# Finer-grained tail of the output stage: the last node block's final matmuls, residual adds and stores, spread over two DMA issuers

A Trainium2 kernel in raw Bass, reviewed for correctness before it was run.

## The reference

~~~python
import numpy as np
import jax
import jax.numpy as jnp
def _softmax(x, axis=-1):
    return jax.nn.softmax(x, axis=axis)
def _gelu(x):
    return jax.nn.gelu(x, approximate=True)
def _silu(x):
    return jax.nn.silu(x)
def _sigmoid(x):
    return jax.nn.sigmoid(x)
def _layernorm(x, axis=-1, eps=1e-05):
    m = jnp.mean(x, axis=axis, keepdims=True)
    v = jnp.var(x, axis=axis, keepdims=True)
    return (x - m) / jnp.sqrt(v + eps)
def _scatter_add(tgt, idx, src, axis=0):
    return tgt.at[idx].add(src)
def _segment_sum(src, seg, n):
    return jax.ops.segment_sum(src, seg, n)
kernel_name = 'mk_adj_preln_d2_adj_r2_8ea906'
def setup_inputs(seed: int=0):
    np.random.seed(seed)
    _w = jnp.asarray
    def _rec_inputs():
        import jax
        import jax.numpy as jnp
        _gk = jax.random.key(seed)
        x = -0.0002928 + 1 * jax.random.normal(jax.random.fold_in(_gk, 1), (2048, 256), jnp.float32)
        _w = (1.0 + jnp.arange(2048, dtype=jnp.float32)) ** (-0.5)
        _w = _w / _w.mean()
        _pij = jnp.clip(0.00195312 * _w[:, None] * _w[None, :], 0.0, 1.0)
        _a = jax.random.uniform(jax.random.fold_in(_gk, 2), (2048, 2048)) < _pij
        adj = _a.astype(jnp.int32)
        return (x, adj)
    x, adj = _rec_inputs()
    def _L0_gnn_setup():
        import jax, jax.numpy as jnp
        import numpy as np
        N, D_IN, D_OUT = (4096, 256, 256)
        key = jax.random.key(seed)
        ks = jax.random.split(key, 8)
        scale_in = 1.0 / np.sqrt(D_IN)
        scale_cat = 1.0 / np.sqrt(2 * D_OUT)
        return {'x': jax.random.normal(ks[0], (N, D_IN), dtype=jnp.float32), 'adj': jax.random.randint(ks[1], (N, N), 0, 2, dtype=jnp.int32), 'W_self': jax.random.uniform(ks[2], (D_IN, D_OUT), jnp.float32, -scale_in, scale_in), 'b_self': jax.random.uniform(ks[3], (D_OUT,), jnp.float32, -scale_in, scale_in), 'W_nb': jax.random.uniform(ks[4], (D_IN, D_OUT), jnp.float32, -scale_in, scale_in), 'b_nb': jax.random.uniform(ks[5], (D_OUT,), jnp.float32, -scale_in, scale_in), 'W_comb': jax.random.uniform(ks[6], (2 * D_OUT, D_OUT), jnp.float32, -scale_cat, scale_cat), 'b_comb': jax.random.uniform(ks[7], (D_OUT,), jnp.float32, -scale_cat, scale_cat)}
    _L0_gnn_all = _L0_gnn_setup()
    _L0_gnn_in = {k: v for k, v in _L0_gnn_all.items() if k in ('W_self', 'b_self', 'W_nb', 'b_nb', 'W_comb', 'b_comb')}
    del _L0_gnn_all
    def _L1_gnn_setup():
        import jax, jax.numpy as jnp
        import numpy as np
        N = 2048
        STATE_DIM = 256
        OUTPUT_DIM = 256
        N_STEPS = 5
        W_STD = 0.02
        def _lin_params(key, out_dim, in_dim):
            W = jax.random.normal(key, (out_dim, in_dim), dtype=jnp.float32) * W_STD
            b = jnp.zeros((out_dim,), dtype=jnp.float32)
            return (W, b)
        key = jax.random.key(seed)
        ks = jax.random.split(key, 10)
        prop_state = jax.random.normal(ks[0], (N, STATE_DIM), dtype=jnp.float32)
        A = jax.random.randint(ks[1], (N, N), 0, 2, dtype=jnp.int64)
        in_W, in_b = _lin_params(ks[2], STATE_DIM, STATE_DIM)
        out_W, out_b = _lin_params(ks[3], STATE_DIM, STATE_DIM)
        r_W, r_b = _lin_params(ks[4], STATE_DIM, 3 * STATE_DIM)
        z_W, z_b = _lin_params(ks[5], STATE_DIM, 3 * STATE_DIM)
        h_W, h_b = _lin_params(ks[6], STATE_DIM, 3 * STATE_DIM)
        o1_W, o1_b = _lin_params(ks[7], STATE_DIM, STATE_DIM)
        o2_W, o2_b = _lin_params(ks[8], OUTPUT_DIM, STATE_DIM)
        return {'prop_state': prop_state, 'A': A, 'in_W': in_W, 'in_b': in_b, 'out_W': out_W, 'out_b': out_b, 'r_W': r_W, 'r_b': r_b, 'z_W': z_W, 'z_b': z_b, 'h_W': h_W, 'h_b': h_b, 'o1_W': o1_W, 'o1_b': o1_b, 'o2_W': o2_W, 'o2_b': o2_b}
    _L1_gnn_all = _L1_gnn_setup()
    _L1_gnn_in = {k: v for k, v in _L1_gnn_all.items() if k in ('in_W', 'in_b', 'out_W', 'out_b', 'r_W', 'r_b', 'z_W', 'z_b', 'h_W', 'h_b', 'o1_W', 'o1_b', 'o2_W', 'o2_b')}
    del _L1_gnn_all
    return {'x': x, 'adj': adj, 'L0_gnn_W_self': _L0_gnn_in['W_self'], 'L0_gnn_b_self': _L0_gnn_in['b_self'], 'L0_gnn_W_nb': _L0_gnn_in['W_nb'], 'L0_gnn_b_nb': _L0_gnn_in['b_nb'], 'L0_gnn_W_comb': _L0_gnn_in['W_comb'], 'L0_gnn_b_comb': _L0_gnn_in['b_comb'], 'L1_gnn_in_W': _L1_gnn_in['in_W'], 'L1_gnn_in_b': _L1_gnn_in['in_b'], 'L1_gnn_out_W': _L1_gnn_in['out_W'], 'L1_gnn_out_b': _L1_gnn_in['out_b'], 'L1_gnn_r_W': _L1_gnn_in['r_W'], 'L1_gnn_r_b': _L1_gnn_in['r_b'], 'L1_gnn_z_W': _L1_gnn_in['z_W'], 'L1_gnn_z_b': _L1_gnn_in['z_b'], 'L1_gnn_h_W': _L1_gnn_in['h_W'], 'L1_gnn_h_b': _L1_gnn_in['h_b'], 'L1_gnn_o1_W': _L1_gnn_in['o1_W'], 'L1_gnn_o1_b': _L1_gnn_in['o1_b'], 'L1_gnn_o2_W': _L1_gnn_in['o2_W'], 'L1_gnn_o2_b': _L1_gnn_in['o2_b']}
def reference(x, adj, L0_gnn_W_self, L0_gnn_b_self, L0_gnn_W_nb, L0_gnn_b_nb, L0_gnn_W_comb, L0_gnn_b_comb, L1_gnn_in_W, L1_gnn_in_b, L1_gnn_out_W, L1_gnn_out_b, L1_gnn_r_W, L1_gnn_r_b, L1_gnn_z_W, L1_gnn_z_b, L1_gnn_h_W, L1_gnn_h_b, L1_gnn_o1_W, L1_gnn_o1_b, L1_gnn_o2_W, L1_gnn_o2_b):
    import jax
    import jax.numpy as jnp
    def _L0_gnn_ref(x, adj, W_self, b_self, W_nb, b_nb, W_comb, b_comb):
        import jax, jax.numpy as jnp
        import numpy as np
        N, D_IN, D_OUT = (4096, 256, 256)
        mask = (adj > 0).astype(x.dtype)
        deg = jnp.sum(mask, axis=1, keepdims=True)
        agg = mask @ x / jnp.maximum(deg, 1.0)
        self_f = x @ W_self + b_self
        nb_f = agg @ W_nb + b_nb
        combined = jnp.concatenate([self_f, nb_f], axis=-1)
        out = combined @ W_comb + b_comb
        return jax.nn.relu(out)
    def _L1_gnn_ref(prop_state, A, in_W, in_b, out_W, out_b, r_W, r_b, z_W, z_b, h_W, h_b, o1_W, o1_b, o2_W, o2_b):
        import jax, jax.numpy as jnp
        import numpy as np
        N = 2048
        STATE_DIM = 256
        OUTPUT_DIM = 256
        N_STEPS = 5
        W_STD = 0.02
        def _lin_params(key, out_dim, in_dim):
            W = jax.random.normal(key, (out_dim, in_dim), dtype=jnp.float32) * W_STD
            b = jnp.zeros((out_dim,), dtype=jnp.float32)
            return (W, b)
        Af = A.astype(prop_state.dtype)
        AfT = Af.T
        state = prop_state
        for _ in range(N_STEPS):
            s_in = state @ in_W.T + in_b
            s_out = state @ out_W.T + out_b
            a_in = Af @ s_in
            a_out = AfT @ s_out
            a = jnp.concatenate([a_in, a_out, state], axis=-1)
            r = jax.nn.sigmoid(a @ r_W.T + r_b)
            z = jax.nn.sigmoid(a @ z_W.T + z_b)
            joined = jnp.concatenate([a_in, a_out, r * state], axis=-1)
            h_hat = jnp.tanh(joined @ h_W.T + h_b)
            state = (1.0 - z) * state + z * h_hat
        out = jnp.tanh(state @ o1_W.T + o1_b) @ o2_W.T + o2_b
        return out
    h = jnp.maximum(_layernorm(x, axis=-1), 0.0)
    x = x + _L0_gnn_ref(h, adj, L0_gnn_W_self, L0_gnn_b_self, L0_gnn_W_nb, L0_gnn_b_nb, L0_gnn_W_comb, L0_gnn_b_comb)
    h = jnp.maximum(_layernorm(x, axis=-1), 0.0)
    x = x + _L1_gnn_ref(h, adj, L1_gnn_in_W, L1_gnn_in_b, L1_gnn_out_W, L1_gnn_out_b, L1_gnn_r_W, L1_gnn_r_b, L1_gnn_z_W, L1_gnn_z_b, L1_gnn_h_W, L1_gnn_h_b, L1_gnn_o1_W, L1_gnn_o1_b, L1_gnn_o2_W, L1_gnn_o2_b)
    return x
_drawn_inputs = setup_inputs
def setup_inputs(seed=0):
    import zlib
    import numpy as np
    out = dict(_drawn_inputs(seed))
    spreads = {'L1_gnn_in_b': (0.0, 0.479),
     'L1_gnn_out_b': (0.0, 0.464),
     'L1_gnn_r_b': (0.0, 0.8),
     'L1_gnn_z_b': (0.0, 0.8),
     'L1_gnn_h_b': (0.0, 0.781),
     'L1_gnn_o1_b': (0.0, 0.1),
     'L1_gnn_o2_b': (0.0, 0.1)}
    factors = {'L0_gnn_b_self': 6.031,
     'L0_gnn_b_nb': 5.329,
     'L0_gnn_b_comb': 3.171,
     'L1_gnn_in_W': 4.72,
     'L1_gnn_out_W': 4.379,
     'L1_gnn_r_W': 8.0,
     'L1_gnn_z_W': 8.0}
    for name, (base, spread) in spreads.items():
        noise = np.random.default_rng([zlib.crc32(name.encode()), seed]).standard_normal(out[name].shape)
        drawn = base * np.exp(spread * noise) if base else spread * noise
        out[name] = jnp.asarray(drawn.astype(out[name].dtype))
    for name, factor in factors.items():
        out[name] = (out[name] * factor).astype(out[name].dtype)
    return out
~~~

## The kernel before

This version passed the check below.

Parts that the change does not touch are left out, as marked.

~~~python
import concourse.bass as bass
from concourse import mybir
from contextlib import ExitStack
FP32 = mybir.dt.float32
FP16 = mybir.dt.float16
BF16 = mybir.dt.bfloat16
INT32 = mybir.dt.int32
ALU = mybir.AluOpType
ACT = mybir.ActivationFunctionType
P = 128
N = 2048
D = 256
NT = N // P
FT = D // P
NB = 4
BN = N // NB
BT = BN // P
GATES = 3 * D
KG = 6
STEPS = 5
HALF = NT // 2
M1, M2, M3, M4, M5, M6, M7 = range(7)
PLAIN = (M1, M6, M5, M2, M7, M3, M4)
EARLY = (M1, M2, M6, M5, M7, M3, M4)
LATE = (M1, M5, M2, M6, M3, M7, M4)
GATE = (M1, M5, M6, M2, M7, M3, M4)
FIRST = -2
LOADS = (M1, M6, M5, M2, M7, M3, M4)
SLOTS = 6
PARTS, AT_U2, AT_U3 = 9, 3, 9
ORDER = (0, 2, 1, 3)
LEAVES = ("L11", "L22", "L12", "L21")
SCALE = 2.0 ** 11
EPS = 1e-5
RING = 3
LEAD = 3
C_ID, C_ONE, C_END = 0, P, 2 * P
STAGE_AT = [8, 13, 14]
H2_BANKS = [6, 6, 6, 4]
H2_AT = 12
HIGH_AT = [1, 4, 8]
LOW_AT = [2, 5, 9]
TURN_AT = [4, 7, 10, 12]
WARM = 10
def graph_net(nc, x, adj, w_in, w_out, wg_t, w0_t, w_comb, w_o, cols, b_comb, o2_b, consts, out):
    ctx = ExitStack()
    with ctx:
        def sb(name, shape, dt):
            return ctx.enter_context(nc.sbuf_tensor(name, shape, dt))
        def sem(name):
            return ctx.enter_context(nc.semaphore(name))
        fused_d = nc.dram_tensor("fused_d", [P, 4, GATES], FP32, kind="Internal").ap()
        x1_d = nc.dram_tensor("x1_d", [P, NT, D], FP32, kind="Internal").ap()
        quad_d = nc.dram_tensor("quad_d", [2, 2, 7, P, HALF, BN], FP16, kind="Internal").ap()
        KB = 1024
# ... lines 56 to 60 left out
        A = at("A", 0, [P, NB, NT, BN], FP16)
        AT = at("AT", 64 * KB, [P, NB, NT, BN], FP16)
        SN = at("SN", 128 * KB, [P, NT, 2, D], FP16)
        work = at("work", 144 * KB, [P, 16384], mybir.dt.uint8)
        WG = at("WG", 160 * KB, [P, KG, GATES], FP32)
        ST = at("ST", 178 * KB, [P, FT, N], FP32)
        H = at("H", 194 * KB, [P, FT, BN], FP32)
        DR = at("DR", 198 * KB, [P, N], FP16)
# ... lines 69 to 72 left out
        LF = at("LF", 32 * KB, [P, 7, HALF, 2, P], FP16)
# ... lines 74 to 83 left out
        XS = at("XS", 152 * KB, [P, 4, BN], FP32)
# ... lines 85 to 91 left out
        first_XS = at("first_XS", 120 * KB, [P, 4, BN], FP32)
        x1o = at("x1o", 96 * KB, [P, NT, D], FP32)
        res = at("res", 112 * KB, [P, NT, D], FP32)
        TT = at("TT", 0, [P, 2, 2, BN], FP32)
        wo = at("wo", 8 * KB, [P, 2, 2 * D], FP32)
# ... lines 97 to 136 left out
        bank = [ctx.enter_context(nc.psum_tensor(f"bank{i}", [P, 512], FP32)) for i in range(8)]
        gate_bank = bank[4:8]
        ld_c, ld_w0, ld_o = sem("ld_c"), sem("ld_w0"), sem("ld_o")
        ld_w = [sem(f"ld_w_{w}") for w in ("in", "out")]
        ld_x = [sem(f"ld_x{i}") for i in range(2)]
        ld_ring = [sem(f"ld_ring{i}") for i in range(RING)]
        st_fused, st_x1, st_out = sem("st_fused"), sem("st_x1"), sem("st_out")
        id16_ready = sem("id16_ready")
        left_ready = sem("left_ready")
        fused_ready = sem("fused_ready")
        fused_out = sem("fused_out")
        w12_out = sem("w12_out")
        setup_done = sem("setup_done")
        w12_sum, gsum, gcol_out = sem("w12_sum"), sem("gsum"), sem("gcol_out")
        warm = sem("warm")
        var_ready, sqrt_ready = sem("var_ready"), sem("sqrt_ready")
        h_ready = sem("h_ready")
        h_hi, h_lo = sem("h_hi"), sem("h_lo")
        hT_ready, hT_act, hT_dve = sem("hT_ready"), sem("hT_act"), sem("hT_dve")
        conv = sem("conv")
        tr_ready = sem("tr_ready")
        at_act, at_dve = sem("at_act"), sem("at_dve")
        mask_ready, mask_used = sem("mask_ready"), sem("mask_used")
        agg_act, agg_dve = sem("agg_act"), sem("agg_dve")
        rdeg_ready = sem("rdeg_ready")
        dense_ready, x1_ready = sem("dense_ready"), sem("x1_ready")
        h2_ready, h2T_ready = sem("h2_ready"), sem("h2T_ready")
        s_act, s_dve = sem("s_act"), sem("s_dve")
        sn_hi, sn_lo = sem("sn_hi"), sem("sn_lo")
        diag_ready = sem("diag_ready")
        deg_ready, deg_out = sem("deg_ready"), sem("deg_out")
        agg_done = sem("agg_done")
        pq_act, pq_dve = sem("pq_act"), sem("pq_dve")
        quads_out, sums_out = sem("quads_out"), [sem(f"sums_out{i}") for i in range(5)]
        quad_sum = sem("quad_sum")
        ld_slot = [sem(f"ld_slot{i}") for i in range(SLOTS)]
        ld_w7, w7_ready = sem("ld_w7"), sem("w7_ready")
        prod_ready = sem("prod_ready")
        prod_act, prod_dve = sem("prod_act"), sem("prod_dve")
        x_ready = sem("x_ready")
        part_ready, part_act, part_dve = sem("part_ready"), sem("part_act"), sem("part_dve")
        value_ready, squashed = sem("value_ready"), sem("squashed")
        rs2_ready, kept_ready = sem("rs2_ready"), sem("kept_ready")
        own_ready, reset_ready = sem("own_ready"), sem("reset_ready")
        late_sum = sem("late_sum")
        moved, node_ready = sem("moved"), sem("node_ready")
        leaf_ready, leaf_act, leaf_sum = sem("leaf_ready"), sem("leaf_act"), sem("leaf_sum")
        leaf_hi, leaf_lo = sem("leaf_hi"), sem("leaf_lo")
        o1_ready, o1_act, o2_ready, o2_dve = sem("o1_ready"), sem("o1_act"), sem("o2_ready"), sem("o2_dve")
        dve_chain = sem("dve_chain")
        block = ctx.enter_context(nc.Block())
        def quad(m, c, half):
            return m[:, c, :, :].rearrange("p (u h q) n -> p u h (q n)", u=2, h=2)[:, :, half, :]
        def half_banks(g):
            return bank[4 * (g % 2):4 * (g % 2) + 4]
        def x_of(n):
            return (X11, X12, X21, X22) if n >= 0 else first_X[n - FIRST]
        def xt_of(n):
            return (XT2, XT3, XT4) if n >= 0 else first_XT[n - FIRST]
        def xs_of(n):
            return XS if n >= 0 else first_XS
        def rt_of(n):
            return (RT2 if n >= 0 else first_RT2), RT3, RT4
        def bufs_of(n):
            return gate_buf if n >= 0 else first_gate
        def gate_place(n, j, op):
            return (LATE if n == FIRST + 1 and j == 0 else GATE).index(op)
        def place(n, x, op):
            return (EARLY if n % 2 == 0 and x == 0 else PLAIN).index(op)
        def act_place(n, x, what):
            return (("m1", "c11", "m5") if n % 2 == 0 and x == 0 else ("m1", "m5", "c11")).index(what)
        def leaf_tiles(p):
            return [(f, BT * (2 * p + h) + q) for f in range(2) for h in range(2) for q in range(BT)]
        @block.sync
        def _(sp):
            x_v = x.rearrange("(t p) d -> p t d", p=P)
            for w, w_half in enumerate((w_in, w_out)):
                sp.dma_start(ioR[:, w], w_half.rearrange("(j p) f -> p j f", p=P)).then_inc(ld_w[w], 16)
                sp.dma_start(wgR[w],
                             wg_t[w * D:w * D + D, :].rearrange("(k p) n -> p k n", p=P)).then_inc(ld_w[w], 16)
            for h in range(2):
                sp.dma_start(xs[:, 8 * h:8 * h + 8, :], x_v[:, 8 * h:8 * h + 8, :]).then_inc(ld_x[h], 16)
            sp.dma_start(w0R, w0_t.rearrange("(j p) n -> p j n", p=P)).then_inc(ld_w0, 16)
            sp.dma_start(wcR, w_comb.rearrange("(j p) n -> p j n", p=P)).then_inc(ld_w0, 16)
            adj_v = adj.rearrange("(b h r p) (c w) -> b c h p r w", b=NB, h=2, r=2, p=P, c=4)
            for k in range(2 * 4 * NB):
                b, c, h = k // 8, k // 2 % 4, k % 2
                if k >= RING:
                    sp.wait_ge(conv, 2 * (k - RING + 1))
                sp.dma_start(ring[:, k % RING, :, :], adj_v[b, c, h]).then_inc(ld_ring[k % RING], 16)
            sp.wait_ge(conv, 4 * NT)
# ... lines 228 to 232 left out
                        sp.dma_start(quad_d[y, p, op].rearrange("p (u q) n -> p u (q n)", u=2),
                                     quad(m, c, half)).then_inc(quads_out, 16)
            for y, m in ((0, AT), (1, A)):
                for i, (op, c, half) in enumerate(((M5, 1, 0), (M6, 1, 1), (M7, 0, 0), (M4, 0, 1))):
                    sp.wait_ge(quad_sum, 4 * y + i + 1)
                    sp.dma_start(quad_d[y, 0, op].rearrange("p (u q) n -> p u (q n)", u=2),
                                 quad(m, c, half)).then_inc(sums_out[y], 16)
            sp.wait_ge(st_fused, 16)
            sp.wait_ge(sums_out[0], 16 * 4)
            own_v = [wg_t[2 * D + w * P:2 * D + w * P + P, :].rearrange("p (j f c) -> p j f c", j=3, f=2)
                     for w in range(2)]
            fused_v = fused_d.rearrange("p (w k) (j f c) -> p w j k f c", w=2, j=3, f=2)
            for op, w, f in ((M1, 0, 0), (M7, 0, 1), (M2, 1, 0), (M4, 1, 1)):
                for j in range(3):
                    sp.dma_start(W7[:, op, j, 0:2, :], fused_v[:, w, j, :, f, :]).then_inc(ld_w7, 16)
                sp.dma_start(W7[:, op, :, 2, :], own_v[w][:, :, f, :]).then_inc(ld_w7, 16)
            for y, m in ((0, AT), (1, A)):
                for i, op in enumerate((M5, M6, M7, M4)):
                    o = spare[i][:, :, :] if i < 2 else quad(m, 2, i - 2)
                    sp.wait_ge(quad_sum, 8 + 4 * y + i + 1)
                    sp.dma_start(quad_d[y, 1, op].rearrange("p (u q) n -> p u (q n)", u=2),
                                 o).then_inc(sums_out[4 if y else 2 + i // 2], 16)
            for e in range(2):
                sp.wait_ge(sums_out[e], 16 * 4)
                sp.wait_ge(sums_out[2 + e], 16 * 2)
            sp.wait_ge(sums_out[4], 16 * 4)
            sp.wait_ge(agg_done, NB)
            for k in range(14 * 2 * (STEPS - 1)):
                n, y, i = k // 14, k // 7 % 2, k % 7
                if k == 3:
                    sp.wait_ge(part_ready, 7 * 5)
                if k == 4:
                    sp.wait_ge(node_ready, 8)
                if k >= SLOTS:
                    o = k - SLOTS
                    sp.wait_ge(prod_ready, 7 * (o // 7) + place(o // 14, o // 7 % 2, LOADS[o % 7]) + 1)
                sp.dma_start(slot[k % SLOTS][:, :, :], quad_d[y, n % 2, LOADS[i]]).then_inc(ld_slot[k % SLOTS], 16)
            sp.wait_ge(prod_ready, 7 * 4 * (STEPS - 1))
            sp.dma_start(wo[:, :, :], w_o.rearrange("(k p) n -> p k n", p=P)).then_inc(ld_o, 16)
            sp.dma_start(x1o[:, :, :], x1_d).then_inc(ld_o, 16)
            sp.dma_start(ob[:, :], o2_b.partition_broadcast(P)).then_inc(ld_o, 16)
            out_v = out.rearrange("(t p) d -> p t d", p=P)
            for b in range(NB):
                sp.wait_ge(o2_dve, 2 * (b + 1))
                sp.dma_start(out_v[:, BT * b:BT * b + BT, :], res[:, BT * b:BT * b + BT, :]).then_inc(st_out, 16)
            sp.wait_ge(st_out, 16 * NB)
        @block.gpsimd
        def _(pool):
            pool.wait_ge(ld_c, 48)
            for w in range(2):
                pool.wait_ge(ld_w[w], 32)
                for j in range(2):
                    nc.gpsimd.tensor_scalar(scaled[:, w, j, :], wgR[w][:, j, :], col[:, 2 * w + j:2 * w + j + 1], None,
                                            ALU.mult).then_inc(gsum, 1)
                pool.wait_ge(gsum, 3 * w + 2)
                nc.gpsimd.tensor_tensor(scaled[:, w, 0, :], scaled[:, w, 0, :], scaled[:, w, 1, :],
                                        ALU.add).then_inc(gsum, 1)
            pool.wait_ge(fused_out, 8)
            pool.dma_start(fused_d, fusedS).then_inc(st_fused, 16)
            for b in range(NB):
                pool.wait_ge(x1_ready, BT * (b + 1))
                pool.dma_start(x1_d[:, BT * b:BT * b + BT, :], xs[:, BT * b:BT * b + BT, :]).then_inc(st_x1, 16)
        @block.tensor
        def _(pe):
            ident = cst[:, C_ID:C_ID + P]
            def mm(o, l, r, start, stop, again=False):
                return pe.matmul(o, l, r, start=start, stop=stop, skip_group_check=again)
            pe.wait_ge(warm, 2)
            for e in range(WARM):
                mm(bank[7][:, :], idle16[:, 0:P], idle16[:, :], True, True)
            for e in range(4):
                w, f = e // 2, e % 2
                if f == 0:
                    pe.wait_ge(ld_w[w], 32)
                if e >= 2:
                    pe.wait_ge(fused_out, 2 * (e - 1))
                for part, (lo, hi) in enumerate(((0, 512), (512, GATES))):
                    for j in range(2):
                        last = mm(bank[4 + 2 * (e % 2) + part][:, 0:hi - lo], ioR[:, w, j, f * P:f * P + P],
                                  wgR[w][:, j, lo:hi], j == 0, j == 1)
                    last.then_inc(fused_ready, 1)
            def turn_h(b):
                pe.wait_ge(h_ready, b + 1)
                if b == 0:
                    pe.wait_ge(gcol_out, 1)
                else:
                    pe.wait_ge(hT_act, b)
                    pe.wait_ge(hT_dve, b)
# ... lines 321 to 440 left out
            def spread_degrees(w):
                for t in range(NT):
                    last = mm(gate_bank[t // BT][:, (t % BT) * P:(t % BT) * P + P], one16[:, :],
                              diag[:, w, t, :], True, True)
                    if t % BT == BT - 1:
# ... lines 446 to 626 left out
            pe.wait_ge(s_act, NB)
            pe.wait_ge(s_dve, NB)
            spread_degrees(1)
            spread(0, 11, NT - BT)
            pe.wait_ge(sn_hi, NB)
            pe.wait_ge(sn_lo, NB)
            spread(0, NT - BT, NT).then_inc(agg_done, 1)
            pe.wait_ge(deg_out, 2 * NB)
            for b in range(1, NB):
                if b > 1:
                    pe.wait_ge(pq_act, 2 * (b - 1))
                    pe.wait_ge(pq_dve, 2 * (b - 1))
                spread(b, 0, NT).then_inc(agg_done, 1)
            for n in range(FIRST, 2 * (STEPS - 1)):
                for x in range(2 if n >= 0 else 0):
                    products(n, x)
                for j in range(3):
                    gate_group(n, j, n // 2 == STEPS - 2)
            pe.wait_ge(ld_o, 48)
            def out1(b):
                if b == 0:
                    pe.wait_ge(node_ready, 8 * STEPS - 4)
                    pe.wait_ge(value_ready, 24 * STEPS - 4)
                if b == 2:
                    pe.wait_ge(node_ready, 8 * STEPS)
                if b >= 2:
                    pe.wait_ge(o1_act, 2 * (b - 1))
                for o in range(2):
                    for f in range(FT):
                        last = mm(bank[2 * (b % 2) + o][:, :], wo[:, f, o * P:o * P + P],
                                  ST[:, f, b * BN:b * BN + BN], f == 0, f == 1)
                    last.then_inc(o1_ready, 1)
            def out2(b):
                pe.wait_ge(o1_act, 2 * (b + 1))
                if b == 0:
                    pe.wait_ge(value_ready, 24 * STEPS)
                if b >= 2:
                    pe.wait_ge(o2_dve, 2 * (b - 1))
                for q in range(BT):
                    for o in range(2):
                        last = mm(gate_bank[2 * (b % 2) + q // 2][:, (q % 2) * D:(q % 2) * D + D],
                                  TT[:, b % 2, o, q * P:q * P + P], wo[:, o, D:2 * D], o == 0, o == 1)
                    if q % 2 == 1:
                        last.then_inc(o2_ready, 1)
            out1(0)
            for b in range(NB):
                if b + 1 < NB:
                    out1(b + 1)
                out2(b)
        @block.scalar
        def _(act):
            def copy(o, i, scale=1.0, **kw):
                return nc.scalar.activation(o, i, ACT.Copy, scale=scale, **kw)
            act.dma_start(cst[:, :], consts).then_inc(ld_c, 16)
            act.dma_start(col[:, :], cols).then_inc(ld_c, 16)
            act.dma_start(b_combR[0:1, :], b_comb).then_inc(ld_c, 16)
            def convert(k, r):
                b, c, h = k // 8, k // 2 % 4, k % 2
                if r == 0:
                    act.wait_ge(ld_ring[k % RING], 16 * (k // RING + 1))
                if k == 16:
                    act.wait_ge(setup_done, 1)
                    act.wait_ge(st_fused, 16)
                t = BT * b + 2 * h + r
                copy(A[:, c, t, :], ring[:, k % RING, r, :],
                     accum_out=degA[:, t, c:c + 1]).then_inc(conv, 1)
            def move_adj(i):
                b, m = i // NT, i % NT
                act.wait_ge(tr_ready, i + 1)
                if i == NT:
                    act.wait_ge(hT_ready, NB)
                    act.wait_ge(h_lo, 4)
                if i == 3 * NT:
                    act.wait_ge(st_fused, 16)
                copy(AT[:, b, m, :], bank[3 + (i + 1) % 3][:, 0:256].bitcast(FP16),
                     accum_out=degT[:, m, b:b + 1]).then_inc(at_act, 1)
            act.wait_ge(warm, 2)
            nc.scalar.activation(nrm[:, 2, 0:1], nrm[:, 3, 0:1], ACT.Sqrt)
            for e in range(4):
                for part, (lo, hi) in enumerate(((0, 512), (512, GATES))):
                    act.wait_ge(fused_ready, 2 * e + part + 1)
                    copy(fusedS[:, e, lo:hi], bank[4 + 2 * (e % 2) + part][:, 0:hi - lo],
                         1.0 / SCALE).then_inc(fused_out, 1)
            act.wait_ge(var_ready, 1)
            nc.scalar.activation(nrm[:, 1, :], nrm[:, 0, :], ACT.Sqrt).then_inc(sqrt_ready, 1)
# ... lines 712 to 815 left out
                p = n % 2
                g = 5 * n + 2 + j
                a, b, c, d = half_banks(g)
                u = n - FIRST
                done = 3 * u + j
                buf = bufs_of(n)[j]
                act.wait_ge(part_ready, 7 * done + gate_place(n, j, M1) + 1)
                copy(m1_buf[:, g % 2, :], a[:, :]).then_inc(part_act, 1)
                act.wait_ge(part_ready, 7 * done + gate_place(n, j, M5) + 1)
                if n == FIRST and j == 1:
                    act.wait_ge(sums_out[4], 16 * 4)
                copy(buf[:, 2, :], c[:, :]).then_inc(part_act, 1)
                fresh_here = j == 0 and p == 1 and not last_step
                if fresh_here:
                    other = half_banks(g - 1)
                    if n < 0:
                        act.wait_ge(quads_out, 16 * 12)
                        act.wait_ge(sums_out[4], 16 * 4)
                    leaf_first(n + 1, LEAVES[0:3], dict(zip(LEAVES, other)))
                for i, tile in enumerate(ORDER):
                    act.wait_ge(value_ready, 12 * u + 4 * j + i + 1)
                    f = tile // 2
                    nc.scalar.activation(buf[:, tile, :], buf[:, tile, :], ACT.Tanh if j == 2 else ACT.Sigmoid,
                                         bias=col[:, 10 + 2 * j + f:11 + 2 * j + f]).then_inc(squashed, 1)
                    if fresh_here and i == 1:
                        leaf_sums(n + 1)
                    if i == 2 and j == 2 and p == 1 and not last_step:
                        leaf_first(n + 2, ("L11",), {"L11": a})
            for b in range(NB):
                out_pq(b)
            for n in range(FIRST, 2 * (STEPS - 1)):
                for x in range(2 if n >= 0 else 0):
                    products(n, x)
                for j in range(3):
                    gate_group(n, j, n // 2 == STEPS - 2)
            for b in range(NB):
                for o in range(2):
                    act.wait_ge(o1_ready, 2 * b + o + 1)
                    if b >= 2:
                        act.wait_ge(o2_ready, 2 * (b - 1))
                    nc.scalar.activation(TT[:, b % 2, o, :], bank[2 * (b % 2) + o][:, :], ACT.Tanh,
                                         bias=col[:, 8 + o:9 + o]).then_inc(o1_act, 1)
        @block.vector
        def _(dve):
            v = nc.vector
            chain = [0]
            def link(ins):
                chain[0] += 1
                ins.then_inc(dve_chain, 1)
                dve.wait_ge(dve_chain, chain[0])
            def row_stats(tiles, base):
                for t in tiles:
                    if base == 0 and len(tiles) == NT and t % 8 == 0:
                        dve.wait_ge(ld_x[t // 8], 16)
                    ins = v.bn_stats(stat[:, t - base, :], xs[:, t, :])
                link(ins)
            def variance(tiles, base):
                for t in tiles:
                    ins = v.bn_aggr(mv[:, t - base, :], stat[:, t - base, :])
                link(ins)
                n = len(tiles)
                v.tensor_scalar(nrm[:, 0, 0:n], mv[:, 0:n, 1], EPS, None, ALU.add).then_inc(var_ready, 1)
            v.memset(idle16, 0.0).then_inc(warm, 1)
            v.memset(nrm[:, 3, 0:1], 1.0).then_inc(warm, 1)
            dve.wait_ge(ld_c, 48)
            link(v.tensor_copy(id16[:, :], cst[:, C_ID:C_ID + P]))
            v.tensor_copy(one16[:, :], cst[:, C_ONE:C_ONE + P]).then_inc(id16_ready, 1)
            for j in range(4):
                ins = v.tensor_scalar(L0[:, j, :], one_col, col[:, 4 + j:5 + j], None, ALU.mult)
            ins.then_inc(left_ready, 1)
            row_stats(range(NT), 0)
            variance(range(NT), 0)
            def newton(n, count):
                dve.wait_ge(sqrt_ready, count)
                ve, rt, sc, rs = (nrm[:, j, 0:n] for j in range(4))
                link(v.reciprocal(sc, rt))
                link(v.tensor_tensor(sc, sc, ve, ALU.mult))
                link(v.tensor_tensor(sc, sc, rt, ALU.add))
                link(v.tensor_scalar(sc, sc, 0.5, None, ALU.mult))
                link(v.reciprocal(rs, sc))
                return rs
            rs = newton(NT, 1)
            link(v.tensor_scalar(rs, rs, SCALE, None, ALU.mult))
            def normal(q):
                for t in range(BT * q, BT * q + BT):
# ... lines 901 to 916 left out
            def move_adj(i):
# ... lines 918 to 921 left out
                v.tensor_scalar(AT[:, b, m, :], bank[3 + (i + 1) % 3][:, 0:256].bitcast(FP16), 1.0, None, ALU.mult,
                                ALU.add, accum_out=degT[:, m, b:b + 1]).then_inc(at_dve, 1)
            def make_mask(i):
                b, m = i // NT, i % NT
# ... lines 926 to 942 left out
            def residual(b, half):
                for q in (2 * half, 2 * half + 1):
# ... lines 945 to 948 left out
                    link(v.scalar_tensor_tensor(out=u, in0=o[:, D:2 * D], scalar=rdeg[:, t:t + 1], in1=bias0,
                                                op0=ALU.mult, op1=ALU.add))
                    link(v.tensor_tensor(u, u, o[:, 0:D], ALU.add))
                    v.scalar_tensor_tensor(out=xs[:, t, :], in0=u, scalar=0.0, in1=xs[:, t, :],
                                           op0=ALU.max, op1=ALU.add).then_inc(x1_ready, 1)
                    dve.wait_ge(x1_ready, t + 1)
            def normed(b, q0, q1):
# ... lines 956 to 1003 left out
            dve.wait_ge(at_act, NT * NB // 2)
            v.tensor_reduce(degs[:, 0, :], degA[:, :, :], mybir.AxisListType.X, ALU.add)
            v.tensor_reduce(degs[:, 1, :], degT[:, :, :], mybir.AxisListType.X, ALU.add)
            row_stats(range(BT * (NB - 1), NT), BT * (NB - 1))
            variance(range(BT * (NB - 1), NT), BT * (NB - 1))
# ... lines 1009 to 1014 left out
            def out_degrees(w, dst):
                for b in range(NB):
                    dve.wait_ge(deg_ready, NB * w + b + 1)
                    v.tensor_copy(dst[:, b * BN:b * BN + BN], gate_bank[b][:, :]).then_inc(deg_out, 1)
            out_degrees(0, degA_all)
            state(NB - 1)
# ... lines 1021 to 1028 left out
            def leaf_sums(i, l21):
# ... lines 1030 to 1032 left out
                dve.wait_ge(leaf_lo, 7 * i + 3)
                v.tensor_tensor(l22, l21, l22, ALU.add).then_inc(leaf_sum, 1)
                dve.wait_ge(leaf_sum, 4 * i + 1)
                v.tensor_tensor(s2, l22, l11, ALU.subtract).then_inc(leaf_sum, 1)
# ... lines 1037 to 1039 left out
            SPLITS = (("L11", M1), ("L22", M4), ("L12", M2), ("S2", M6), ("S1", M5), ("S3", M7), ("S4", M3))
# ... lines 1041 to 1075 left out
            def products(n, x):
# ... lines 1077 to 1085 left out
                taken("m1")
                v.tensor_tensor(u2, b[:, :], m1, ALU.add).then_inc(prod_dve, 1)
                dve.wait_ge(prod_ready, base + place(n, x, M7) + 1)
                v.tensor_tensor(u3, b[:, :], m1, ALU.add).then_inc(prod_dve, 1)
                dve.wait_ge(prod_ready, base + place(n, x, M3) + 1)
                dve.wait_ge(prod_dve, 5 * done + 1)
                v.tensor_tensor(x2[:, 0, :], c[:, :], u2, ALU.add).then_inc(prod_dve, 1)
                dve.wait_ge(prod_dve, 5 * done + 2)
                taken("m5")
                v.tensor_tensor(x2[:, 1, :], u3, m5, ALU.add).then_inc(prod_dve, 1)
                if x == 1:
                    dve.wait_ge(prod_dve, 5 * done + 4)
                    dve.wait_ge(x_ready, 4 * u + 1)
                    v.tensor_tensor(XT2[:, :, :], X22[:, :, :], X12[:, :, :], ALU.subtract).then_inc(x_ready, 1)
                dve.wait_ge(prod_ready, base + place(n, x, M4) + 1)
                v.tensor_tensor(x1[:, 1, :], b[:, :], m1, ALU.add).then_inc(prod_dve, 1)
                taken("c11")
                dve.wait_ge(prod_dve, 5 * done + 5)
# ... lines 1104 to 1156 left out
            def gate_group(n, j, last_step):
# ... lines 1158 to 1173 left out
                def add_bias(o, i, f, nodes):
                    t = 2 * j + f
                    step(v.scalar_tensor_tensor(out=o, in0=degA_all[:, nodes], scalar=gcol[:, 0, t:t + 1],
                                                in1=i, op0=ALU.mult, op1=ALU.add))
                    own_wait()
                    return v.scalar_tensor_tensor(out=o, in0=degT_all[:, nodes], scalar=gcol[:, 1, t:t + 1],
                                                  in1=o, op0=ALU.mult, op1=ALU.add)
                def ready(op):
                    dve.wait_ge(part_ready, 7 * done + gate_place(n, j, op) + 1)
# ... lines 1183 to 1194 left out
                own_wait()
                step(v.tensor_tensor(buf[:, 1, :], products_of(M6), buf[:, 1, :], ALU.add))
                if not late:
                    assert parts[0] == PARTS * done + AT_U2
# ... lines 1199 to 1208 left out
                own_wait()
                step(v.tensor_tensor(u3, products_of(M7), m1, ALU.add))
                assert parts[0] == PARTS * done + AT_U3 == PARTS * (done + 1)
                own_wait()
                v.tensor_tensor(buf[:, 2, :], u3, buf[:, 2, :], ALU.add).then_inc(value_ready, 1)
                if late:
                    v.tensor_tensor(buf[:, 3, :], products_of(M7), buf[:, 3, :], ALU.add).then_inc(late_sum, 1)
                if j == 1:
                    reset_sums(n)
# ... lines 1218 to 1221 left out
                ready(M3)
                v.tensor_tensor(buf[:, 1, :], products_of(M3), buf[:, 1, :], ALU.add).then_inc(value_ready, 1)
                if fresh_here:
                    leaf_low(n + 1, 3, 7)
# ... lines 1226 to 1234 left out
                if late:
                    dve.wait_ge(late_sum, 1)
                v.tensor_tensor(buf[:, 3, :], products_of(M4), buf[:, 3, :], ALU.add).then_inc(value_ready, 1)
                if j == 2:
                    renew(n, 2)
# ... lines 1240 to 1253 left out
            quad_sums(1, 0)
            dve.wait_ge(ld_w7, 16 * 16)
            w = [W7[:, m, :, :, :].rearrange("p j k c -> p (j k c)") for m in range(7)]
            for i, (o, i0, i1, op) in enumerate(((M5, M7, M4, ALU.add), (M7, M1, M7, ALU.subtract),
                                                 (M6, M5, M1, ALU.subtract), (M3, M2, M6, ALU.subtract))):
                v.tensor_tensor(w[o], w[i0], w[i1], op).then_inc(w7_ready, 1)
                dve.wait_ge(w7_ready, i + 1)
            dve.wait_ge(sums_out[2], 16 * 2)
            quad_sums(1, 1)
            dve.wait_ge(agg_done, NB)
            dve.wait_ge(s_act, NB)
            dve.wait_ge(s_dve, NB)
            own_sums(FIRST)
            out_pq(3)
            dve.wait_ge(pq_act, 2 * 4)
            dve.wait_ge(pq_dve, 2 * 4)
            dve.wait_ge(x_ready, 4)
            first_change(FIRST + 1)
            last_chain = chain[0]
            for n in range(FIRST, 2 * (STEPS - 1)):
                if n >= 0:
                    if n % 2 == 0:
                        i = n + 1
                        leaf_low(i, 1, 3)
                        leaf_sums(i, half_banks(5 * n - 1)[1])
                        leaf_low(i, 3, 7)
                    products(n, 0)
                    own_sums(n)
                    products(n, 1)
                for j in range(3):
                    if j == 1:
                        reset_times_state(n, 2, 4)
                        if n == FIRST:
                            dve.wait_ge(sums_out[4], 16 * 4)
                    if j == 2:
                        keep(n)
                    gate_group(n, j, n // 2 == STEPS - 2)
            dve.wait_ge(ld_o, 48)
            for t in range(NT):
                ins = v.tensor_tensor(x1o[:, t, :], x1o[:, t, :], ob[:, :], ALU.add)
            ins.then_inc(dve_chain, 1)
            dve.wait_ge(dve_chain, last_chain + 1)
            for e in range(2 * NB):
                dve.wait_ge(o2_ready, e + 1)
                tiles = slice(2 * e, 2 * e + 2)
                v.tensor_tensor(res[:, tiles, :].rearrange("p t d -> p (t d)"),
                                gate_bank[e % 4][:, :],
                                x1o[:, tiles, :].rearrange("p t d -> p (t d)"), ALU.add).then_inc(o2_dve, 1)
def kernel(**inputs):
    import numpy as np
    import concourse.bacc as bacc
    from concourse.bass_utils import run_bass_kernel_spmd
    a = {k: np.asarray(v) for k, v in inputs.items()}
    f = np.float32
    consts = np.zeros((P, C_END), f)
    consts[:, C_ID:C_ID + P] = np.eye(P, dtype=f)
    consts[:, C_ONE:C_ONE + P] = 1.0
    two = lambda v: v.reshape(2, P).T
    arrays = {
        "x": a["x"], "adj": a["adj"],
        "w_in": a["L1_gnn_in_W"], "w_out": a["L1_gnn_out_W"],
        "wg_t": np.concatenate([a["L1_gnn_r_W"].T, a["L1_gnn_z_W"].T, a["L1_gnn_h_W"].T], 1),
        "w0_t": np.concatenate([a["L0_gnn_W_self"].T, a["L0_gnn_W_nb"].T], 1),
        "w_comb": a["L0_gnn_W_comb"],
        "w_o": np.concatenate([a["L1_gnn_o1_W"].T, a["L1_gnn_o2_W"].T], 1),
        "cols": np.concatenate([two(a["L1_gnn_in_b"]), two(a["L1_gnn_out_b"]), two(a["L0_gnn_b_self"]),
                                two(a["L0_gnn_b_nb"]), two(a["L1_gnn_o1_b"])]
                               + [two(a[f"L1_gnn_{g}_b"]) for g in "rzh"], 1),
        "b_comb": a["L0_gnn_b_comb"][None],
        "o2_b": a["L1_gnn_o2_b"],
        "consts": consts,
    }
    arrays = {k: np.ascontiguousarray(v) for k, v in arrays.items()}
    nc = bacc.Bacc("TRN2", target_bir_lowering=False, num_devices=1)
    args = [nc.dram_tensor(f"in_{k}", v.shape, mybir.dt.from_np(v.dtype), kind="ExternalInput").ap()
            for k, v in arrays.items()]
    out = nc.dram_tensor("out", (N, D), FP32, kind="ExternalOutput").ap()
    graph_net(nc, *args, out)
    r = run_bass_kernel_spmd(nc, [{f"in_{k}": v for k, v in arrays.items()}], core_ids=[0])
    return r.results[0]["out"]
~~~

## The change

The change shortens the end of the kernel, where the last output block waits for a full pair of tiles before it is added and stored. The PE signals after tile 14 as well as after tile 15, the Vector engine adds the last two tiles one at a time, and their stores go out separately. Tile 14 leaves on the ScalarE queue and tile 15 on the SP queue, so the final add and store of one tile overlap the work on the other. A new semaphore, `st_last`, covers the ScalarE store, and SP waits for it before the program ends.

~~~diff
--- before.py
+++ after.py
@@ -181,8 +181,9 @@
         late_sum = sem("late_sum")
         moved, node_ready = sem("moved"), sem("node_ready")
         leaf_ready, leaf_act, leaf_sum = sem("leaf_ready"), sem("leaf_act"), sem("leaf_sum")
         leaf_hi, leaf_lo = sem("leaf_hi"), sem("leaf_lo")
+        st_last = sem("st_last")
         o1_ready, o1_act, o2_ready, o2_dve = sem("o1_ready"), sem("o1_act"), sem("o2_ready"), sem("o2_dve")
         dve_chain = sem("dve_chain")
         block = ctx.enter_context(nc.Block())
         def quad(m, c, half):
@@ -271,12 +272,17 @@
             sp.dma_start(wo[:, :, :], w_o.rearrange("(k p) n -> p k n", p=P)).then_inc(ld_o, 16)
             sp.dma_start(x1o[:, :, :], x1_d).then_inc(ld_o, 16)
             sp.dma_start(ob[:, :], o2_b.partition_broadcast(P)).then_inc(ld_o, 16)
             out_v = out.rearrange("(t p) d -> p t d", p=P)
-            for b in range(NB):
+            for b in range(NB - 1):
                 sp.wait_ge(o2_dve, 2 * (b + 1))
                 sp.dma_start(out_v[:, BT * b:BT * b + BT, :], res[:, BT * b:BT * b + BT, :]).then_inc(st_out, 16)
-            sp.wait_ge(st_out, 16 * NB)
+            sp.wait_ge(o2_dve, 2 * NB - 1)
+            sp.dma_start(out_v[:, NT - 4:NT - 2, :], res[:, NT - 4:NT - 2, :]).then_inc(st_out, 16)
+            sp.wait_ge(o2_dve, 2 * NB + 1)
+            sp.dma_start(out_v[:, NT - 1, :], res[:, NT - 1, :]).then_inc(st_out, 16)
+            sp.wait_ge(st_out, 16 * (NB + 1))
+            sp.wait_ge(st_last, 16)
         @block.gpsimd
         def _(pool):
             pool.wait_ge(ld_c, 48)
             for w in range(2):
@@ -665,9 +671,9 @@
                 for q in range(BT):
                     for o in range(2):
                         last = mm(gate_bank[2 * (b % 2) + q // 2][:, (q % 2) * D:(q % 2) * D + D],
                                   TT[:, b % 2, o, q * P:q * P + P], wo[:, o, D:2 * D], o == 0, o == 1)
-                    if q % 2 == 1:
+                    if q % 2 == 1 or (b == NB - 1 and q == 2):
                         last.then_inc(o2_ready, 1)
             out1(0)
             for b in range(NB):
                 if b + 1 < NB:
@@ -854,8 +860,10 @@
                     if b >= 2:
                         act.wait_ge(o2_ready, 2 * (b - 1))
                     nc.scalar.activation(TT[:, b % 2, o, :], bank[2 * (b % 2) + o][:, :], ACT.Tanh,
                                          bias=col[:, 8 + o:9 + o]).then_inc(o1_act, 1)
+            act.wait_ge(o2_dve, 2 * NB)
+            act.dma_start(out.rearrange("(t p) d -> p t d", p=P)[:, NT - 2, :], res[:, NT - 2, :]).then_inc(st_last, 16)
         @block.vector
         def _(dve):
             v = nc.vector
             chain = [0]
@@ -1292,14 +1300,19 @@
             for t in range(NT):
                 ins = v.tensor_tensor(x1o[:, t, :], x1o[:, t, :], ob[:, :], ALU.add)
             ins.then_inc(dve_chain, 1)
             dve.wait_ge(dve_chain, last_chain + 1)
-            for e in range(2 * NB):
+            for e in range(2 * NB - 1):
                 dve.wait_ge(o2_ready, e + 1)
                 tiles = slice(2 * e, 2 * e + 2)
                 v.tensor_tensor(res[:, tiles, :].rearrange("p t d -> p (t d)"),
                                 gate_bank[e % 4][:, :],
                                 x1o[:, tiles, :].rearrange("p t d -> p (t d)"), ALU.add).then_inc(o2_dve, 1)
+            for e in range(2):
+                dve.wait_ge(o2_ready, 2 * NB + e)
+                t = NT - 2 + e
+                v.tensor_tensor(res[:, t, :], gate_bank[3][:, e * D:e * D + D], x1o[:, t, :],
+                                ALU.add).then_inc(o2_dve, 1)
 def kernel(**inputs):
     import numpy as np
     import concourse.bacc as bacc
     from concourse.bass_utils import run_bass_kernel_spmd
~~~

## The check

The check is the build for the chip, then a run in the instruction-level simulator with its race detector on. The run must end, and the outputs must be finite and agree with the reference within bounds. The ways it can end:

A. it passes
B. a data race: two accesses to the same memory (SBUF, PSUM or DRAM) that nothing orders, a PSUM bank conflict among them
C. a semaphore race: a wait that different increments can meet, or an increment or clear that is not ordered with a wait and can change what the wait sees
D. deadlock or hang: instructions wait on each other for ever, whether the build finds the cycle, the simulator stops, or the run times out
E. NaN or inf turns up in an output or on the way
F. wrong values: finite, but they differ from the reference by more than the check allows
G. a read of memory that was never written or still holds another tile's data, or an access out of bounds
H. the build refuses the kernel: no space, an operand or instruction that the hardware rules do not allow, or a check of the builder such as low-precision accumulation
I. the chip stops the program with an error

## The review, before the run

**PSUM, `gate_bank[3]` (most risk).** In `out2(3)` the output is `gate_bank[2 * (b % 2) + q // 2]`. Tiles q=0 and q=1 go to `gate_bank[2]`; q=2 and q=3 both go to `gate_bank[3]`, at columns 0:256 and 256:512.

Before the change, the Vector engine read this bank only after the increment on q=3, when the PE had finished with it. Now `if q % 2 == 1 or (b == NB - 1 and q == 2)` also signals after q=2.

The Vector engine waits `dve.wait_ge(o2_ready, 2 * NB + e)`. For e=0 that is 8, which q=2 meets. It then reads `gate_bank[3][:, e * D:e * D + D]`, columns 0:256.

The PE goes straight on to the two q=3 matmuls, which write columns 256:512 of the same bank on all 128 partitions. No PE wait stands between q=2 and q=3; the only `o2_dve` wait is at the head of `out2` (`2 * (b - 1)` = 4). The e=0 read and the q=3 writes are therefore unordered.

The columns are disjoint, so no value is overwritten. The Trainium skill's PSUM page, however, makes the unit of conflict the bank and 32-partition quadrant. It reports a TensorE write against a VectorE read as a collision even at disjoint columns.

In time, q=3 is at least two passes of 256 columns, over 200 ns. By the skill's VectorE cost formula the read takes about (120+256)/0.96 ≈ 390 ns, starting at the end of q=2. Overlap is likely, and an ordering check needs no actual overlap.

The visible older code of `spread_degrees` and `out2` hands over a bank only when the PE has finished with it. `spread_degrees` signals at `t % BT == BT - 1`, and the old `out2` signalled only at odd q. This change breaks that pattern.

**Accumulation bits.** The q=3 start clears written-bits for the bank, but q=2's group is already closed and its data stays. The old version had the same two groups in the bank.

**`o2_ready` counts.** Blocks 0 to 2 give 6; block 3 gives 7 (q=1), 8 (q=2), 9 (q=3). The seven-trip loop waits 1..7, and its last trip reads `gate_bank[2]` into tiles 12 and 13. The final two trips wait 8 and 9. ScalarE's waits of 2 and 4 fall before the extra increment and keep their meaning.

**`o2_dve` counts.** Seven pair adds and two single adds make 9. SP waits 2, 4, 6, then 7 for tiles 12–13 and 9 for tile 15. ScalarE waits 8 for tile 14. Only the Vector engine increments it. The PE's waits of 2 and 4 are unchanged.

**Stores.** `st_out` receives 3+1+1 = 5 DMAs, or 80, matching `16 * (NB + 1)`. `st_last` gets one 16 and one wait. The slices 0–11, 12–13, 14 and 15 cover `out` once without overlap. Each store follows the add that filled its `res` tiles.

**Deadlock.** ScalarE's final wait comes after all its Tanh work, and the Vector engine needs nothing later from ScalarE. SP's `st_last` wait depends only on that DMA. No cycle.

**Shapes and dtypes.** `res[:, t, :]`, the half bank and `x1o[:, t, :]` are all [128, 256] fp32, with one PSUM input. DMA sides match at [128, 256]. One more semaphore is inside the 256 on the core, of which some are reserved.

**Numerics.** The same matmuls and adds in the same order per element.

The least trusted place is the Vector read of `gate_bank[3]` at `o2_ready` 8 while q=3 is still being written. The main doubt is whether the detector judges PSUM by bank or only by byte range; by byte range the version would pass.

Chances: A 0.22, B 0.71, C 0.02, D 0.01, E 0.005, F 0.01, G 0.01, H 0.01, I 0.005.

Forecast: B.

## The result

The version failed with a data race.

~~~text
PsumBankConflict: PSUM bank conflict (core 0): DVE READ(bank7) and the earlier PE WRITE(bank7) both use PSUM bank 7, partitions 0-31, and nothing orders them: the earlier instruction is PE instruction #4089 and engine DVE is only synchronized with PE instructions through #4087. Two engines may not access one 2048-byte PSUM bank within the same 32-partition quadrant at the same time, reads included and whether or not their bytes overlap (here partitions 0-127 on PE and 0-127 on DVE): the bank is one single-ported RAM per partition and the hardware does not arbitrate. On trn2 the NEFF runs to completion and NRT reports TRAINIUM_NC_ERROR_TYPE_PSUM_COLLISION (NRT_EXEC_COMPLETED_WITH_ERR, code 1004), a colliding read can return corrupted data and a colliding Activation or DVE write is mostly dropped; measured for every pairing of a PE write, an Activation read or write and a DVE read or write in one block, clean across quadrants and across banks. Order the two with a semaphore wait, or put them on different banks. (neuron-cc's scheduler fences such pairs, in a pass concourse does not run; Tile serializes the accesses to each PSUM bank.)
Prior Instruction I-5270 :  PE Matmult out=[dt.float32@bank7_set+256:[[512, 128], [1, 256]]] in=[dt.float32@wo_108_set+768:[[1024, 128], [1, 256]], dt.float32@TT_107_set+1920:[[2048, 128], [1, 128]]] start_tensor_calc=False stop_tensor_calc=True tile_size=(128, 128) tile_position=(0, 0)  update:S[o2_ready]++1
Current Instruction I-8833 : DVE TensorTensor wait:S[o2_ready]>=8 out=[dt.float32@res_106_set+3584:[[4096, 128], [1, 256]]] in=[dt.float32@bank7_set:[[512, 128], [1, 256]], dt.float32@x1o_105_set+3584:[[4096, 128], [1, 256]]] op=AluOpType.add  update:S[o2_dve]++1
~~~

## The repair

A later version passed the same check. Against the failing version:

~~~diff
--- before.py
+++ after.py
@@ -663,20 +663,23 @@
                                   ST[:, f, b * BN:b * BN + BN], f == 0, f == 1)
                     last.then_inc(o1_ready, 1)
             def out2(b):
                 pe.wait_ge(o1_act, 2 * (b + 1))
                 if b == 0:
                     pe.wait_ge(value_ready, 24 * STEPS)
                 if b >= 2:
                     pe.wait_ge(o2_dve, 2 * (b - 1))
                 for q in range(BT):
+                    to = gate_bank[2 * (b % 2) + q // 2][:, (q % 2) * D:(q % 2) * D + D]
+                    if b == NB - 1 and q == BT - 1:
+                        to = bank[0][:, 0:D]
                     for o in range(2):
-                        last = mm(gate_bank[2 * (b % 2) + q // 2][:, (q % 2) * D:(q % 2) * D + D],
+                        last = mm(to,
                                   TT[:, b % 2, o, q * P:q * P + P], wo[:, o, D:2 * D], o == 0, o == 1)
                     if q % 2 == 1 or (b == NB - 1 and q == 2):
                         last.then_inc(o2_ready, 1)
             out1(0)
             for b in range(NB):
                 if b + 1 < NB:
                     out1(b + 1)
                 out2(b)
         @block.scalar
@@ -1304,19 +1307,19 @@
             for e in range(2 * NB - 1):
                 dve.wait_ge(o2_ready, e + 1)
                 tiles = slice(2 * e, 2 * e + 2)
                 v.tensor_tensor(res[:, tiles, :].rearrange("p t d -> p (t d)"),
                                 gate_bank[e % 4][:, :],
                                 x1o[:, tiles, :].rearrange("p t d -> p (t d)"), ALU.add).then_inc(o2_dve, 1)
             for e in range(2):
                 dve.wait_ge(o2_ready, 2 * NB + e)
                 t = NT - 2 + e
-                v.tensor_tensor(res[:, t, :], gate_bank[3][:, e * D:e * D + D], x1o[:, t, :],
+                v.tensor_tensor(res[:, t, :], (gate_bank[3], bank[0])[e][:, 0:D], x1o[:, t, :],
                                 ALU.add).then_inc(o2_dve, 1)
 def kernel(**inputs):
     import numpy as np
     import concourse.bacc as bacc
     from concourse.bass_utils import run_bass_kernel_spmd
     a = {k: np.asarray(v) for k, v in inputs.items()}
     f = np.float32
     consts = np.zeros((P, C_END), f)
     consts[:, C_ID:C_ID + P] = np.eye(P, dtype=f)
~~~

## Which parts matter

Each of these was run through the same check:

- only the part of the repair at lines 672 to 673 (from `for o in range(2):`) of the failing version: passed the check
- only the part of the repair at lines 1313 to 1313 (from `v.tensor_tensor(res[:, t, :], gate_bank[3][:, e * D:e * D + D], x1o[:,`) of the failing version: failed with a data race, as before

## Why

**The fault.** Two half-bank outputs share `gate_bank[3]`, which is `bank[7]`, and the change hands over the first half with the second still to be written. In `out2` the target is `gate_bank[2 * (b % 2) + q // 2]`, so for b=3 both q=2 and q=3 land there, at columns 0:256 and 256:512.

The added condition `if q % 2 == 1 or (b == NB - 1 and q == 2):` makes the PE signal after q=2. The counts are 6 increments from blocks 0 to 2, then 7 at q=1, 8 at q=2 and 9 at q=3.

The Vector engine's e=0 trip waits `dve.wait_ge(o2_ready, 2 * NB + e)`, which is 8, and reads `gate_bank[3][:, e * D:e * D + D]`. The PE has no wait between q=2 and q=3, so nothing orders its two q=3 matmuls with that read.

**The message.** The DVE instruction waits `S[o2_ready]>=8` and writes `res` at element 3584 = 14 × 256, so it is the tile 14 add. The PE instruction writes `bank7` at column 256. Its `TT` offset 1920 = 1024 + 512 + 384 gives b%2=1, o=1, q=3, and `wo` offset 768 = 512 + 256 agrees with o=1. It is the second matmul of q=3.

The detector had DVE synchronized with PE only through #4087, and this matmul is #4089. That fits #4087 being the last matmul of q=2. The columns are disjoint, but the rule counts bank and partition quadrant, not bytes.

**The repair.** The PE part sends q=3 of the last block to `bank[0][:, 0:D]`. `bank[7]` then has no PE write after the eighth increment, so the conflict is gone. Run alone, this part passed.

`bank[0]` is free at that point. Its last writer is `out1(2)` with o=0, and ScalarE's Tanh read of it is covered by the wait for `o1_act` 8 at the head of `out2(3)`. `out1(3)` uses banks 2 and 3.

The Vector part, `(gate_bank[3], bank[0])[e][:, 0:D]`, run alone failed as before, because the PE still wrote `bank[7]`. It plays no part in removing the conflict, but correctness needs it.

With the PE part alone, e=1 still reads `gate_bank[3]` columns 256:512, which nothing in block 3 writes any more. The last writer there is `out2(1)` with q=3, tile 7. Block 2 uses `gate_bank[0]` and `gate_bank[1]`, and the start of q=2 clears the bank's written-bits but not its data. By the code, tile 15 would then get tile 7's product added to its own `x1o`.

So the PE part alone removes the race but leaves a wrong operand that the check did not catch. Both parts together are the cure.

**Not settled.** The bounds are not printed, and the values of the PE-only run are not shown. That the difference stayed inside the bounds is an inference. It is plausible because `o2_W` keeps its 0.02 spread: over 256 terms with |tanh| at most 1, the product has a spread of at most about 0.02 × 16 = 0.32, and it is added to a residual. Whether the read and write overlapped in simulated time is also not shown.

## On a chip

It could do harm. The Trainium skill's page "PSUM — Partial Sum Buffer" reports that a TensorE write against a VectorE read in one bank and quadrant raises `PSUM_COLLISION` (status 1004) even at disjoint columns, and that colliding reads mostly return wrong data. That the two accesses would overlap in time here is an estimate, not shown on a chip.

## The review in hindsight

The review was right in the letter and the place. The deciding step was mapping q=2 and q=3 of the last block to one bank, counting the new signal as value 8, and then looking for a PE wait between the two: "No PE wait stands between q=2 and q=3". It then judged the pair by bank and quadrant instead of stopping at "The columns are disjoint".

Its stated doubt was whether the detector works by byte range. The message settles that: it applies "whether or not their bytes overlap". The counts of `o2_ready`, `o2_dve`, `st_out` and `st_last` were also worked through and nothing in the result contradicts them.

No real flaw shows. The overlap was given as an estimate and the verdict did not depend on it.

## What to carry to other kernels

When a signal is moved earlier so that a consumer can start on part of a result, check what else the producer still writes in that PSUM bank and those quadrants. Disjoint columns do not make it safe; look for a wait that orders the read with those writes, or for a different bank.

When an output is moved to another bank, move its reader too and confirm who last used the new bank. Here the writer's half alone passed the check although, by the code, the reader was left on an earlier tile's data, so a pass within bounds does not prove that the right operand was read.
